# A change to a kernel

A Trainium2 kernel in raw Bass. Each change is traced through the code before it is run; then its result is given, and at the end why.

## The inputs

From the reference program:

~~~python
kernel_name = 'mk_conv_seq_d1_conv_nchw256_3f3193'
_drawn_inputs = setup_inputs
def setup_inputs(seed: int = 0):
    np.random.seed(seed)
    _w = jnp.asarray
    def _rec_inputs():
        import jax
        import jax.numpy as jnp
        _gk = jax.random.key(seed)
        x = -0.0002023 + 1 * jax.random.normal(jax.random.fold_in(_gk, 1), (32, 256, 28, 28), jnp.float32)
        return x
    x = _rec_inputs()
    def _L0_conv_setup():
        import jax, jax.numpy as jnp
        import numpy as np
        KH = KW = 9
        PAD = KH // 2
        NUM_LEVELS = 2
        ANG_LEVELS = 6
        FACBASE = 2
        NBINS = NUM_LEVELS * ANG_LEVELS
        BH, BW = (4, 3)
        EPS = 1e-05
        DN = ('NCHW', 'OIHW', 'NCHW')
        def _logpolar_masks():
            masks = np.zeros((NBINS, 1, KH, KW), np.float32)
            cy, cx = (KH // 2, KW // 2)
            two_pi = 2.0 * np.pi
            for i in range(KH):
                for j in range(KW):
                    dy, dx = (i - cy, j - cx)
                    r = np.hypot(dy, dx)
                    if r < 1.0:
                        continue
                    lev = int(np.floor(np.log(r) / np.log(FACBASE)))
                    lev = min(max(lev, 0), NUM_LEVELS - 1)
                    th = np.arctan2(dy, dx) % two_pi
                    ang = min(int(th / (two_pi / ANG_LEVELS)), ANG_LEVELS - 1)
                    masks[lev * ANG_LEVELS + ang, 0, i, j] = 1.0
            cnt = masks.sum(axis=(1, 2, 3), keepdims=True)
            return masks / np.maximum(cnt, 1.0)
        _MASKS = _logpolar_masks()
        def log_pooling(x):
            B, C, H, W = x.shape
            k = jnp.asarray(_MASKS, dtype=x.dtype)
            y = jax.lax.conv_general_dilated(x.reshape(B * C, 1, H, W), k, (1, 1), [(PAD, PAD), (PAD, PAD)], dimension_numbers=DN)
            y = y.reshape(B, C, BH, BW, H, W)
            y = y.transpose(0, 1, 4, 2, 5, 3)
            return y.reshape(B, C, BH * H, BW * W)
        key = jax.random.key(seed)
        ks = jax.random.split(key, 4)
        B, C, H, W = (32, 256, 28, 28)
        return {'x': jax.random.normal(ks[0], (B, C, H, W), jnp.float32), 'w_conv1': jax.random.normal(ks[1], (C, C, BH, BW), jnp.float32) * 0.02, 'w_center': jax.random.normal(ks[2], (C, C, 1, 1), jnp.float32) * 0.05, 'b_center': jax.random.normal(ks[3], (C,), jnp.float32) * 0.01, 'gamma': jnp.ones((C,), jnp.float32), 'beta': jnp.zeros((C,), jnp.float32)}
    _L0_conv_all = _L0_conv_setup()
    _L0_conv_in = {k: v for k, v in _L0_conv_all.items() if k in ('w_conv1', 'w_center', 'b_center', 'gamma', 'beta', )}
    del _L0_conv_all
    return {
        "x": x,
        "L0_conv_w_conv1": _L0_conv_in["w_conv1"],
        "L0_conv_w_center": _L0_conv_in["w_center"],
        "L0_conv_b_center": _L0_conv_in["b_center"],
        "L0_conv_gamma": _L0_conv_in["gamma"],
        "L0_conv_beta": _L0_conv_in["beta"],
    }
def setup_inputs(seed=0):
    import zlib
    import numpy as np
    out = dict(_drawn_inputs(seed))
    spreads = {'L0_conv_gamma': (1.0, 0.2), 'L0_conv_beta': (0.0, 0.1)}
    factors = {}
    for name, (base, spread) in spreads.items():
        noise = np.random.default_rng([zlib.crc32(name.encode()), seed]).standard_normal(out[name].shape)
        drawn = base * np.exp(spread * noise) if base else spread * noise
        out[name] = jnp.asarray(drawn.astype(out[name].dtype))
    for name, factor in factors.items():
        out[name] = (out[name] * factor).astype(out[name].dtype)
    return out
~~~

## The kernel

This version passes the check below.

~~~python
from contextlib import ExitStack
import concourse.bass as bass
import numpy as np
from concourse import mybir
def conv_bn_relu_program(nc, x, w_bins, w_center, b_center, gamma, beta, out, y_dram):
    F32 = mybir.dt.float32
    F32R = mybir.dt.float32r
    ALU = mybir.AluOpType
    ACT = mybir.ActivationFunctionType
    AXIS_X = mybir.AxisListType.X
    IMAGES, CHANNELS, H, W = x.shape
    P = 128
    CH = CHANNELS // P
    HW = H * W
    U = W // 2
    HALF = U * H
    EPS = 1e-5
    PAIRS = IMAGES // 2
    CENTER, BELOW, BELOW_LEFT, ABOVE, ABOVE_RIGHT, PAIR_BELOW, PAIR_ABOVE, RIGHT, LEFT, FIRST_POOLED = range(10)
    PLANES = [((0, H), (2, W)),
              ((0, H), (0, W - 2)),
              ((0, H), (0, W - 2)),
              ((0, H), (2, W)),
              ((0, H - 2), (0, W)),
              ((2, H), (0, W))]
    POOLED = len(PLANES)
    PLANE = H * (W - 2)
    TAPS = FIRST_POOLED + POOLED
    GROUPS = [(0, 3, 1.0, 0), (3, 5, -1.0, 0), (5, 7, 1.0, 0),
              (7, 9, 1.0 / 2, 1), (9, 11, 1.0 / 14, 2), (11, 15, 1.0 / 11, 3)]
    GROUP_OF_POOLED = {0: 4, 2: 5}
    LOADS = [(1, 0, 4), (7, 4, 2), (9, 6, 2), (11, 8, 4)]
    SPLIT_SLOTS = 6
    SUM_SLOTS = 4
    RING, LATE, LATEST = 2, 2, 3
    TAIL = 1 + RING + LATE + LATEST + LATE
    ROUNDS, REST = divmod(IMAGES, TAIL)
    BANKS = [[0, 2], [4, 0]]
    SHARED = [0, 1]
    COMMON = 6
    x_img = x.rearrange("n (p c) h w -> n p c (h w)", p=P)
    out_img = out.rearrange("n (p c) h w -> n p (c h w)", p=P)
    w_bins_v = w_bins.rearrange("(p c) k o -> p c k o", p=P)
    w_center_v = w_center.rearrange("(p c) o -> p c o", p=P)
    ctx = ExitStack()
    with ctx:
        def sb(name, shape, dt=F32):
            return ctx.enter_context(nc.sbuf_tensor(name, shape, dt))
        def sem(name):
            return ctx.enter_context(nc.semaphore(name))
        with ExitStack() as weights:
            w_hi, w_lo = [], []
            for c in range(CH):
                for kind, split in (("hi", w_hi), ("lo", w_lo)):
                    split.append(weights.enter_context(
                        nc.sbuf_tensor(f"w_{kind}{c}", [P, TAPS, CHANNELS], F32R)))
        late = sb("late", [P, CH * LATE, TAPS * CHANNELS])
        with ExitStack() as pieces:
            pieces_size = [0]
            def piece_of(name, shape):
                pieces_size[0] += -(-int(np.prod(shape[1:])) // 8) * 8
                return pieces.enter_context(nc.sbuf_tensor(name, shape, F32))
            x_pad = piece_of("x_pad", [P, W + 4, H + 2])
            row2 = piece_of("row2", [P, W + 3, H + 8])
            row3 = piece_of("row3", [P, W + 2, H + 3])
            row3v = piece_of("row3v", [P, W + 2, H + 5])
            box3 = piece_of("box3", [P, W + 2, H + 4])
            box4 = piece_of("box4", [P, W + 2, H + 3])
            ends = piece_of("ends", [P, W, H + 4])
            pooled = piece_of("pooled", [P, SUM_SLOTS, PLANE])
        latest = sb("latest", [P, pieces_size[0]])[:, 0:LATEST * 2 * CH * HW]\
            .rearrange("p (d b c f) -> p d b c f", d=LATEST, b=2, c=CH)
        x_stage = sb("x_stage", [P, CH, HW])
        x_hi = sb("x_hi", [P, CH, W, H + 2], F32R)
        x_lo = sb("x_lo", [P, CH, W, H + 2], F32R)
        d_hi = sb("d_hi", [P, W + 1, H + 2], F32R)
        d_lo = sb("d_lo", [P, W + 1, H + 2], F32R)
        v_hi = sb("v_hi", [P, W, H + 1], F32R)
        v_lo = sb("v_lo", [P, W, H + 1], F32R)
        def over_slots(first, rows, cols):
            flat = pooled[:, :, :].rearrange("p a f -> p (a f)")
            return flat[:, first * PLANE:first * PLANE + rows * cols].rearrange("p (w h) -> p w h", h=cols)
        d_sum = [over_slots(2 * c, W + 1, H) for c in range(CH)]
        v_sum = [over_slots(2 - 2 * c, W, H + 1) for c in range(CH)]
        pooled_hi = sb("pooled_hi", [P, SPLIT_SLOTS, PLANE], F32R)
        pooled_lo = sb("pooled_lo", [P, SPLIT_SLOTS, PLANE], F32R)
        common = sb("common", [P, CH, U, H])
        y_stage = sb("y_stage", [P, CH, HW])
        w_stage = sb("w_stage", [P, CH, TAPS, CHANNELS])
        ring = w_stage[:, :, :, :].rearrange("p c k o -> p (c k o)")[:, 0:RING * 2 * CH * HW]\
            .rearrange("p (d b c f) -> p d b c f", d=RING, b=2, c=CH)
        def late_slot(k):
            both = late[:, k, 0:2 * CH * HW].rearrange("p (b c f) -> p b c f", b=2, c=CH)
            return both[:, 0], both[:, 1]
        slots = [(y_stage, x_stage)] + [(ring[:, d, 0], ring[:, d, 1]) for d in range(RING)]\
            + [late_slot(k) for k in range(LATE)] + [(latest[:, k, 0], latest[:, k, 1]) for k in range(LATEST)]\
            + [late_slot(LATE + k) for k in range(LATE)]
        pivot_stats = sb("pivot_stats", [P, CH, 2, 6])
        pivot_moments = sb("pivot_moments", [P, CH, 2])
        minus_pivot = sb("minus_pivot", [P, CH])
        sums = sb("sums", [P, 2, CH, IMAGES])
        totals = sb("totals", [P, 2, CH])
        square = sb("square", [P, CH])
        mean = sb("mean", [P, CH])
        bias = sb("bias", [P, CH])
        gam = sb("gam", [P, CH])
        bet = sb("bet", [P, CH])
        var = sb("var", [P, CH])
        std = sb("std", [P, CH])
        rstd = sb("rstd", [P, CH])
        newton = sb("newton", [P, CH])
        bn_scale = sb("bn_scale", [P, CH])
        bn_shift = sb("bn_shift", [P, CH])
        acc = ctx.enter_context(nc.psum_tensor("acc", [P, 8, 512], F32))
        params_loaded = sem("params_loaded")
        w_loaded = [[sem(f"w_loaded{c}{g}") for g in range(len(LOADS))] for c in range(CH)]
        w_pairs_ready = sem("w_pairs_ready")
        w_hi_ready = sem("w_hi_ready")
        w_lo_ready = sem("w_lo_ready")
        borders_zeroed = sem("borders_zeroed")
        x_loaded = [sem(f"x_loaded{c}") for c in range(CH)]
        x_pad_ready = sem("x_pad_ready")
        x_hi_ready = sem("x_hi_ready")
        x_lo_ready = sem("x_lo_ready")
        d_sum_ready = sem("d_sum_ready")
        d_hi_ready = sem("d_hi_ready")
        d_lo_ready = sem("d_lo_ready")
        windows_done = sem("windows_done")
        v_sum_ready = sem("v_sum_ready")
        v_hi_ready = sem("v_hi_ready")
        v_lo_ready = sem("v_lo_ready")
        row2_ready = sem("row2_ready")
        row3_ready = sem("row3_ready")
        row3v_ready = sem("row3v_ready")
        box3_ready = sem("box3_ready")
        box4_ready = sem("box4_ready")
        ends_ready = sem("ends_ready")
        pooled_ready = sem("pooled_ready")
        pooled_hi_ready = sem("pooled_hi_ready")
        pooled_lo_ready = sem("pooled_lo_ready")
        pooled_done = sem("pooled_done")
        common_copied = sem("common_copied")
        banks_taken = sem("banks_taken")
        pivot_ready = sem("pivot_ready")
        y_measured = sem("y_measured")
        y_saved = sem("y_saved")
        bn_chain = sem("bn_chain")
        var_ready = sem("var_ready")
        std_ready = sem("std_ready")
        bn_ready = sem("bn_ready")
        tail_loaded = [sem(f"tail_loaded{d}") for d in range(TAIL)]
        scaled = sem("scaled")
        relu_done = sem("relu_done")
        stored = [sem(f"stored{d}") for d in range(TAIL)]
        BORDERS = 18
        KINDS = 2
        MOMENTS = KINDS * CH
        BANKS_FREE = 3
        COMMON_FREE = 1
        def wait_from_one(engine, semaphore, count):
            if isinstance(count, int) and count <= 0:
                return
            engine.wait_ge(semaphore, count)
        def plane_size(m):
            (h0, h1), (w0, w1) = PLANES[m]
            return (h1 - h0) * (w1 - w0)
        def tail_image(round_, d):
            return TAIL * round_ + d - 1
        block = ctx.enter_context(nc.Block())
        @block.gpsimd
        def _(pool):
            n = 0
            for edge in (std[:, :], x_pad[:, 0:2, :], x_pad[:, W + 2:W + 4, :], x_pad[:, 2:W + 2, 0:H + 2:H + 1],
                         x_hi[:, 0, :, 0:H + 2:H + 1], x_lo[:, 0, :, 0:H + 2:H + 1],
                         x_hi[:, 1, :, 0:H + 2:H + 1], x_lo[:, 1, :, 0:H + 2:H + 1],
                         d_hi[:, :, 0:H + 2:H + 1], d_lo[:, :, 0:H + 2:H + 1],
                         row2[:, :, :],
                         row3[:, :, 0:1], row3[:, :, H + 1:H + 3],
                         row3v[:, :, 0:2], row3v[:, :, H + 3:H + 5],
                         box3[:, :, 0:H + 4:H + 3],
                         ends[:, :, 0:2], ends[:, :, H + 2:H + 4]):
                if edge.dtype == F32R:
                    edge = edge.bitcast(F32)
                nc.gpsimd.memset(edge, 0.0).then_inc(borders_zeroed, 1)
                n += 1
            assert n == BORDERS
        @block.sync
        def _(sp):
            def load_set(image, c):
                sp.dma_start(x_stage[:, c],
                             x_img[bass.ds(image, 1), :, c].rearrange("n p f -> p (n f)"))\
                    .then_inc(x_loaded[c], 16)
            def load_weights(c):
                sp.dma_start(w_stage[:, c, CENTER, :], w_center_v[:, c, :]).then_inc(w_loaded[c][0], 16)
                for g, (tap, first, count) in enumerate(LOADS):
                    sp.dma_start(w_stage[:, c, tap:tap + count, :], w_bins_v[:, c, first:first + count, :])\
                        .then_inc(w_loaded[c][g], 16)
            def image_steps(image, first=False, last=False):
                if not last:
                    for c in range(CH):
                        sp.wait_ge(x_lo_ready, 2 * image + c + 1)
                        load_set(image + 1, c)
                if not first:
                    sp.wait_ge(banks_taken, 2 * image + BANKS_FREE)
                    sp.dma_start(y_dram[bass.ds(image - 1, 1)].rearrange("n p f -> p (n f)"),
                                 y_stage[:, :, :].rearrange("p c f -> p (c f)")).then_inc(y_saved, 16)
            def tail_load(round_, d):
                y_slot, x_slot = slots[d]
                image = tail_image(round_, d)
                sp.dma_start(y_slot[:, :, :].rearrange("p c f -> p (c f)"),
                             y_dram[bass.ds(image, 1)].rearrange("n p f -> p (n f)"))\
                    .then_inc(tail_loaded[d], 16)
                sp.dma_start(x_slot[:, :, :].rearrange("p c f -> p (c f)"),
                             x_img[bass.ds(image, 1)].rearrange("n p c f -> p (n c f)"))\
                    .then_inc(tail_loaded[d], 16)
            def reload(round_, d):
                sp.wait_ge(stored[d], 16 * round_)
                tail_load(round_, d)
            load_set(0, 0)
            load_weights(0)
            load_set(0, 1)
            load_weights(1)
            for dst, src in ((bias, b_center), (gam, gamma), (bet, beta)):
                sp.dma_start(dst[:, :], src).then_inc(params_loaded, 16)
            image_steps(0, first=True)
            with sp.Fori(1, IMAGES - 1) as image:
                image_steps(image)
            sp.wait_ge(y_saved, 16 * TAIL)
            sp.wait_ge(w_lo_ready, CH * len(GROUPS))
            for d in range(1, 1 + RING):
                tail_load(0, d)
            image_steps(IMAGES - 1, last=True)
            sp.wait_ge(pooled_done, POOLED * (2 * IMAGES - 1))
            for d in range(1 + RING, 1 + RING + LATE):
                tail_load(0, d)
            sp.wait_ge(pooled_lo_ready, 2 * POOLED * IMAGES)
            for d in range(1 + RING + LATE, TAIL - LATE):
                tail_load(0, d)
            sp.wait_ge(pooled_done, POOLED * 2 * IMAGES)
            for d in range(TAIL - LATE, TAIL):
                tail_load(0, d)
            sp.wait_ge(y_saved, 16 * (IMAGES - 1))
            with sp.Fori(1, ROUNDS) as round_:
                for d in range(TAIL):
                    reload(round_, d)
            for d in range(REST):
                reload(ROUNDS, d)
            for d in range(TAIL):
                sp.wait_ge(stored[d], 16 * (ROUNDS + (d < REST)))
        @block.scalar
        def _(act):
            def split_weights(c, groups):
                for g in groups:
                    a, b, factor, load = GROUPS[g]
                    act.wait_ge(w_loaded[c][load], 32 if load == 0 else 16)
                    if a == PAIR_BELOW:
                        act.wait_ge(w_pairs_ready, c + 1)
                    nc.scalar.activation(w_hi[c][:, a:b, :], w_stage[:, c, a:b, :], ACT.Copy,
                                         scale=factor).then_inc(w_hi_ready, 1)
            def spread_x(s, c, image):
                act.wait_ge(x_loaded[c], 16 * (image + 1))
                x_in = x_stage[:, c].rearrange("p (h w) -> p w h", w=W)
                nc.scalar.activation(x_pad[:, 2:W + 2, 1:H + 1], x_in, ACT.Copy).then_inc(x_pad_ready, 1)
                wait_from_one(act, windows_done, s - 1)
                nc.scalar.activation(x_hi[:, c, :, 1:H + 1], x_in, ACT.Copy).then_inc(x_hi_ready, 1)
            def split_pooled(n, k):
                size = plane_size(k % POOLED)
                wait_from_one(act, pooled_done, n - SPLIT_SLOTS + 1)
                act.wait_ge(pooled_ready, n + 1)
                nc.scalar.activation(pooled_hi[:, k % SPLIT_SLOTS, 0:size], pooled[:, k % SUM_SLOTS, 0:size],
                                     ACT.Copy).then_inc(pooled_hi_ready, 1)
            def measure(image, o):
                act.wait_ge(banks_taken, 2 * (image + 1) + BANKS_FREE)
                act.wait_ge(pivot_ready, 1)
                act.wait_ge(common_copied, image + 1 + COMMON_FREE)
                used_up = common[:, :, :, :].rearrange("p c u h -> p (c u h)")
                for kind, function in enumerate((ACT.Identity, ACT.Square)):
                    wait_from_one(act, y_measured, MOMENTS * image + KINDS * o + kind)
                    nc.scalar.activation(used_up, y_stage[:, o], function, bias=minus_pivot[:, o:o + 1],
                                         accum_out=sums[:, kind, o, bass.ds(image, 1)]).then_inc(y_measured, 1)
            def image_steps(image, first=False, last=False):
                for c in range(CH):
                    s = 2 * image + c
                    n = POOLED * s
                    k = POOLED * c
                    wait_from_one(act, windows_done, s)
                    act.wait_ge(d_sum_ready, s + 1)
                    nc.scalar.activation(d_hi[:, :, 1:H + 1], d_sum[c], ACT.Copy).then_inc(d_hi_ready, 1)
                    act.wait_ge(v_sum_ready, s + 1)
                    nc.scalar.activation(v_hi[:, :, :], v_sum[c], ACT.Copy).then_inc(v_hi_ready, 1)
                    if c == 1 and not first:
                        measure(image - 1, 1)
                    if first and c == 0:
                        split_weights(0, [3, 4, 5])
                    split_pooled(n, k)
                    split_pooled(n + 1, k + 1)
                    if first and c == 0:
                        split_weights(1, [0, 1, 2])
                    if not (last and c == CH - 1):
                        spread_x(s + 1, 1 - c, image + c)
                    for m in range(2, POOLED - 1):
                        split_pooled(n + m, k + m)
                    if c == CH - 1:
                        act.wait_ge(windows_done, s + 1)
                        wait_from_one(act, y_measured, MOMENTS * image)
                        nc.scalar.activation(common[:, :, :, :].rearrange("p c u h -> p c (u h)"),
                                             acc[:, COMMON:COMMON + CH, 0:HALF], ACT.Copy)\
                            .then_inc(common_copied, 1)
                    if first and c == 0:
                        split_weights(1, [3, 4, 5])
                    split_pooled(n + POOLED - 1, k + POOLED - 1)
                    if c == 0 and not first:
                        measure(image - 1, 0)
            def store(round_, d):
                image = IMAGES - 1 if isinstance(round_, int) and round_ == d == 0 else tail_image(round_, d)
                act.dma_start(out_img[bass.ds(image, 1)].rearrange("n p f -> p (n f)"),
                              slots[d][1][:, :, :].rearrange("p c f -> p (c f)")).then_inc(stored[d], 16)
            def tail_round(round_, count):
                for d in range(count):
                    turn = round_ * TAIL + d
                    x_slot = slots[d][1]
                    for o in range(CH):
                        act.wait_ge(scaled, CH * turn + o + 1)
                        nc.scalar.activation(x_slot[:, o], x_slot[:, o], ACT.Relu,
                                             bias=bn_shift[:, o:o + 1]).then_inc(relu_done, 1)
                    act.wait_ge(relu_done, CH * (turn + 1))
                    store(round_, d)
            act.sem_inc(common_copied, COMMON_FREE)
            act.wait_ge(borders_zeroed, 1)
            nc.scalar.activation(std[:, :], std[:, :], ACT.Sqrt)
            act.wait_ge(borders_zeroed, BORDERS)
            spread_x(0, 0, 0)
            split_weights(0, [0, 1, 2])
            image_steps(0, first=True)
            with act.Fori(1, IMAGES - 1) as image:
                image_steps(image)
            image_steps(IMAGES - 1, last=True)
            for o in range(CH):
                measure(IMAGES - 1, o)
            act.wait_ge(var_ready, 1)
            nc.scalar.activation(std[:, :], var[:, :], ACT.Sqrt).then_inc(std_ready, 1)
            act.wait_ge(bn_ready, 1)
            tail_round(0, TAIL)
            with act.Fori(1, ROUNDS) as round_:
                tail_round(round_, TAIL)
            tail_round(ROUNDS, REST)
        @block.vector
        def _(dve):
            add = lambda out_, a, b: nc.vector.tensor_tensor(out_, a, b, ALU.add)
            sub = lambda out_, a, b: nc.vector.tensor_tensor(out_, a, b, ALU.subtract)
            chain = [0]
            def link(ins):
                chain[0] += 1
                ins.then_inc(bn_chain, 1)
                dve.wait_ge(bn_chain, chain[0])
            def pair_weights(c):
                dve.wait_ge(w_loaded[c][0], 32)
                add(w_stage[:, c, PAIR_BELOW:PAIR_ABOVE + 1, :], w_stage[:, c, BELOW:ABOVE_RIGHT + 1:2, :],
                    w_stage[:, c, BELOW + 1:ABOVE_RIGHT + 1:2, :]).then_inc(w_pairs_ready, 1)
            def split_weights(c, groups):
                for g in groups:
                    a, b, factor, _ = GROUPS[g]
                    dve.wait_ge(w_hi_ready, c * len(GROUPS) + g + 1)
                    nc.vector.scalar_tensor_tensor(
                        out=w_lo[c][:, a:b, :].rearrange("p k o -> p (k o)"),
                        in0=w_stage[:, c, a:b, :].rearrange("p k o -> p (k o)"), scalar=factor,
                        in1=w_hi[c][:, a:b, :].bitcast(F32).rearrange("p k o -> p (k o)"),
                        op0=ALU.mult, op1=ALU.subtract).then_inc(w_lo_ready, 1)
            def piece(source, left, top, m, dw, dh):
                (h0, h1), (w0, w1) = PLANES[m]
                return source[:, w0 + dw - left:w1 + dw - left, h0 + dh - top:h1 + dh - top]
            def box3_at(m, dw, dh):
                return piece(box3, -1, -2, m, dw, dh)
            def box4_at(m, dw, dh):
                return piece(box4, -1, -3, m, dw, dh)
            def row2_at(m, dw, dh):
                return piece(row2, -2, -4, m, dw, dh)
            def ends_at(m, dh):
                return piece(ends, 0, -2, m, 0, dh)
            def lo_of_pooled(n, k):
                size = plane_size(k % POOLED)
                dve.wait_ge(pooled_hi_ready, n + 1)
                sub(pooled_lo[:, k % SPLIT_SLOTS, 0:size], pooled[:, k % SUM_SLOTS, 0:size],
                    pooled_hi[:, k % SPLIT_SLOTS, 0:size].bitcast(F32)).then_inc(pooled_lo_ready, 1)
            def take_banks(image, parity):
                dve.wait_ge(pooled_done, 2 * POOLED * (image + 1))
                dve.wait_ge(common_copied, image + 1 + COMMON_FREE)
                wait_from_one(dve, y_saved, 16 * image)
                wait_from_one(dve, y_measured, MOMENTS * image)
                for o in (SHARED[parity], 1 - SHARED[parity]):
                    bank = BANKS[parity][o]
                    y_out = y_stage[:, o].rearrange("p (u q h) -> p q u h", q=2, h=H)
                    terms = common[:, o].rearrange("p (q u) h -> p q u h", q=1).to_broadcast([P, 2, U, H])
                    add(y_out, acc[:, bank:bank + 2, 0:HALF].rearrange("p q (u h) -> p q u h", h=H),
                        terms).then_inc(banks_taken, 1)
            def make_pivot():
                dve.wait_ge(banks_taken, 2 + BANKS_FREE)
                for o in range(CH):
                    for half in range(2):
                        link(nc.vector.bn_stats(pivot_stats[:, o, half, :],
                                                y_stage[:, o, half * HALF:(half + 1) * HALF]))
                for o in range(CH):
                    link(nc.vector.bn_aggr(pivot_moments[:, o, :],
                                           pivot_stats[:, o].rearrange("p a b -> p (a b)")))
                nc.vector.tensor_scalar(minus_pivot[:, :], pivot_moments[:, :, 0], -1.0, None, ALU.mult)\
                    .then_inc(pivot_ready, 1)
            def image_steps(image, parity, first=False, second=False):
                for c in range(CH):
                    s = 2 * image + c
                    n = POOLED * s
                    k = POOLED * c
                    def pooled_sum(m, a, b):
                        wait_from_one(dve, pooled_lo_ready, n + m - SUM_SLOTS + 1)
                        if m == 0:
                            dve.wait_ge(d_lo_ready, s + 1)
                        if m == 2:
                            dve.wait_ge(v_lo_ready, s + 1)
                        (_, _), (w0, w1) = PLANES[m]
                        slot = pooled[:, (k + m) % SUM_SLOTS, 0:plane_size(m)]
                        add(slot.rearrange("p (w h) -> p w h", w=w1 - w0), a, b).then_inc(pooled_ready, 1)
                    dve.wait_ge(x_hi_ready, s + 1)
                    sub(x_lo[:, c, :, 1:H + 1], x_stage[:, c].rearrange("p (h w) -> p w h", w=W),
                        x_hi[:, c, :, 1:H + 1].bitcast(F32)).then_inc(x_lo_ready, 1)
                    if first and c == 0:
                        pair_weights(0)
                        split_weights(0, [0, 1, 2])
                    wait_from_one(dve, pooled_ready, n)
                    dve.wait_ge(x_pad_ready, s + 1)
                    add(row2[:, 1:2 + W, 4:4 + H], x_pad[:, 1:2 + W, 1:1 + H],
                        x_pad[:, 2:3 + W, 1:1 + H]).then_inc(row2_ready, 1)
                    wait_from_one(dve, pooled_lo_ready, n - 2)
                    sub(d_sum[c][:, 0:W + 1:2, :], x_pad[:, 1:2 + W:2, 1:1 + H], x_pad[:, 2:3 + W:2, 1:1 + H])
                    sub(d_sum[c][:, 1:W:2, :], x_pad[:, 3:3 + W:2, 1:1 + H], x_pad[:, 2:2 + W:2, 1:1 + H])\
                        .then_inc(d_sum_ready, 1)
                    wait_from_one(dve, pooled_lo_ready, n)
                    add(v_sum[c], x_pad[:, 2:2 + W, 0:H + 1], x_pad[:, 2:2 + W, 1:H + 2])\
                        .then_inc(v_sum_ready, 1)
                    dve.wait_ge(row2_ready, s + 1)
                    add(row3[:, :, 1:1 + H], row2[:, 0:2 + W, 4:4 + H], x_pad[:, 2:4 + W, 1:1 + H])\
                        .then_inc(row3_ready, 1)
                    dve.wait_ge(d_hi_ready, s + 1)
                    sub(d_lo[:, :, 1:H + 1], d_sum[c], d_hi[:, :, 1:H + 1].bitcast(F32))\
                        .then_inc(d_lo_ready, 1)
                    if first and c == 0:
                        split_weights(0, [3])
                    add(ends[:, :, 2:2 + H], x_pad[:, 0:W, 1:1 + H], x_pad[:, 4:4 + W, 1:1 + H])\
                        .then_inc(ends_ready, 1)
                    dve.wait_ge(row3_ready, s + 1)
                    add(row3v[:, :, 2:3 + H], row3[:, :, 0:1 + H], row3[:, :, 1:2 + H])\
                        .then_inc(row3v_ready, 1)
                    dve.wait_ge(v_hi_ready, s + 1)
                    sub(v_lo[:, :, :], v_sum[c], v_hi[:, :, :].bitcast(F32)).then_inc(v_lo_ready, 1)
                    if first and c == 0:
                        split_weights(0, [4, 5])
                        pair_weights(1)
                    if c == 0 and not first:
                        take_banks(image - 1, 1 - parity)
                    dve.wait_ge(row3v_ready, s + 1)
                    add(box4[:, :, :], row3v[:, :, 0:3 + H], row3v[:, :, 2:5 + H]).then_inc(box4_ready, 1)
                    add(box3[:, :, 1:3 + H], row3v[:, :, 1:3 + H], row3[:, :, 1:3 + H])\
                        .then_inc(box3_ready, 1)
                    dve.wait_ge(box4_ready, s + 1)
                    pooled_sum(0, box4_at(0, -3, -3), row2_at(0, -4, -4))
                    pooled_sum(1, box4_at(1, 3, 0), row2_at(1, 3, 4))
                    dve.wait_ge(box3_ready, s + 1)
                    pooled_sum(2, box3_at(2, 3, -2), row2_at(2, 3, -4))
                    lo_of_pooled(n, k)
                    pooled_sum(3, box3_at(3, -3, 2), row2_at(3, -4, 4))
                    lo_of_pooled(n + 1, k + 1)
                    dve.wait_ge(ends_ready, s + 1)
                    pooled_sum(4, box3_at(4, 0, 3), ends_at(4, 4))
                    lo_of_pooled(n + 2, k + 2)
                    pooled_sum(5, box3_at(5, 0, -3), ends_at(5, -4))
                    for m in range(3, POOLED):
                        lo_of_pooled(n + m, k + m)
                    if first and c == 0:
                        split_weights(1, range(len(GROUPS)))
                    if second and c == 0:
                        make_pivot()
            dve.sem_inc(banks_taken, BANKS_FREE)
            dve.wait_ge(borders_zeroed, BORDERS)
            image_steps(0, 0, first=True)
            image_steps(1, 1, second=True)
            with dve.Fori(1, PAIRS) as pair:
                image_steps(2 * pair, 0)
                image_steps(2 * pair + 1, 1)
            take_banks(IMAGES - 1, 1)
            dve.wait_ge(y_measured, MOMENTS * IMAGES)
            link(nc.vector.reduce_sum(totals[:, :, :], sums[:, :, :, :], AXIS_X))
            link(nc.vector.tensor_scalar(totals[:, :, :], totals[:, :, :], 1.0 / (IMAGES * HW), None, ALU.mult))
            link(nc.vector.tensor_tensor(square[:, :], totals[:, 0, :], totals[:, 0, :], ALU.mult))
            link(sub(var[:, :], totals[:, 1, :], square[:, :]))
            nc.vector.tensor_scalar(var[:, :], var[:, :], 0.0, EPS, ALU.max, ALU.add).then_inc(var_ready, 1)
            dve.wait_ge(params_loaded, 48)
            dve.wait_ge(pivot_ready, 1)
            link(sub(mean[:, :], totals[:, 0, :], minus_pivot[:, :]))
            link(add(mean[:, :], mean[:, :], bias[:, :]))
            link(sub(bn_shift[:, :], bias[:, :], mean[:, :]))
            dve.wait_ge(std_ready, 1)
            link(nc.vector.reciprocal(rstd[:, :], std[:, :]))
            link(nc.vector.tensor_tensor(newton[:, :], rstd[:, :], rstd[:, :], ALU.mult))
            link(nc.vector.tensor_tensor(newton[:, :], newton[:, :], var[:, :], ALU.mult))
            link(nc.vector.tensor_scalar(newton[:, :], newton[:, :], -0.5, 1.5, ALU.mult, ALU.add))
            link(nc.vector.tensor_tensor(rstd[:, :], rstd[:, :], newton[:, :], ALU.mult))
            link(nc.vector.tensor_tensor(bn_scale[:, :], rstd[:, :], gam[:, :], ALU.mult))
            link(nc.vector.tensor_tensor(bn_shift[:, :], bn_shift[:, :], bn_scale[:, :], ALU.mult))
            add(bn_shift[:, :], bn_shift[:, :], bet[:, :]).then_inc(bn_ready, 1)
            def scale_image(d):
                y_slot, x_slot = slots[d]
                for o in range(CH):
                    x_t = x_slot[:, o].rearrange("p (h w) -> p w h", w=W)
                    nc.vector.scalar_tensor_tensor(
                        out=x_t, in0=y_slot[:, o].rearrange("p (w h) -> p w h", h=H),
                        scalar=bn_scale[:, o:o + 1], in1=x_t, op0=ALU.mult, op1=ALU.add).then_inc(scaled, 1)
            def scale_loaded(round_, d):
                dve.wait_ge(tail_loaded[d], 32 * round_ if d == 0 else 32 * round_ + 32)
                scale_image(d)
            scale_image(0)
            for d in range(1, TAIL):
                scale_loaded(0, d)
            with dve.Fori(1, ROUNDS) as round_:
                for d in range(TAIL):
                    scale_loaded(round_, d)
            for d in range(REST):
                scale_loaded(ROUNDS, d)
        @block.tensor
        def _(pe):
            def products(c, o, tap, bank, hi, lo, us, hs, w0, h0, start=False, stop=False):
                outs = slice(o * P, (o + 1) * P)
                place = acc[:, bank, 0:HALF].rearrange("p (u h) -> p u h", h=H)[:, us[0]:us[1], hs[0]:hs[1]]
                hi_in, lo_in = (a[:, w0:w0 + 2 * (us[1] - us[0]) - 1:2, h0:h0 + hs[1] - hs[0]]
                                for a in (hi, lo))
                nc.tensor.matmul(place, w_hi[c][:, tap, outs], hi_in, start=start, stop=False)
                nc.tensor.matmul(place, w_lo[c][:, tap, outs], hi_in, start=False, stop=False)
                return nc.tensor.matmul(place, w_hi[c][:, tap, outs], lo_in, start=False, stop=stop)
            ALL_U, ALL_H = (0, U), (0, H)
            with pe.Fori(0, PAIRS) as pair:
                for parity in range(2):
                    image = 2 * pair + parity
                    for c in range(CH):
                        s = 2 * image + c
                        start = c == 0
                        def weights_split(g):
                            pe.wait_ge(w_lo_ready, c * len(GROUPS) + g + 1)
                        weights_split(0)
                        pe.wait_ge(x_lo_ready, s + 1)
                        xs = (x_hi[:, c], x_lo[:, c])
                        if c == 0:
                            pe.wait_ge(banks_taken, 2 * image - 2 + BANKS_FREE)
                            pe.wait_ge(common_copied, image + COMMON_FREE)
                        for o in (1 - SHARED[parity], SHARED[parity]):
                            even = BANKS[parity][o]
                            odd = even + 1
                            shared = o == SHARED[parity]
                            if c == 0 and shared:
                                pe.wait_ge(banks_taken, 2 * image - 1 + BANKS_FREE)
                            products(c, o, CENTER, even, *xs, ALL_U, ALL_H, 0, 1, start=start)
                            products(c, o, CENTER, odd, *xs, ALL_U, ALL_H, 1, 1, start=start)
                            if not shared:
                                weights_split(2)
                            products(c, o, PAIR_BELOW, COMMON + o, *xs, ALL_U, ALL_H, 0, 2, start=start)
                            products(c, o, PAIR_ABOVE, COMMON + o, *xs, ALL_U, ALL_H, 1, 0, stop=not start)
                            if not shared:
                                pe.wait_ge(d_lo_ready, s + 1)
                            products(c, o, BELOW_LEFT, even, d_hi, d_lo, ALL_U, ALL_H, 0, 2)
                            products(c, o, BELOW, odd, d_hi, d_lo, ALL_U, ALL_H, 1, 2)
                            products(c, o, ABOVE, even, d_hi, d_lo, ALL_U, ALL_H, 1, 0)
                            products(c, o, ABOVE_RIGHT, odd, d_hi, d_lo, ALL_U, ALL_H, 2, 0)
                            if not shared:
                                weights_split(3)
                                pe.wait_ge(v_lo_ready, s + 1)
                            products(c, o, RIGHT, even, v_hi, v_lo, ALL_U, ALL_H, 1, 1)
                            products(c, o, RIGHT, odd, v_hi, v_lo, (0, U - 1), ALL_H, 2, 1)
                            products(c, o, LEFT, even, v_hi, v_lo, (1, U), ALL_H, 1, 0)
                            last = products(c, o, LEFT, odd, v_hi, v_lo, ALL_U, ALL_H, 0, 0)
                        last.then_inc(windows_done, 1)
                        for m, (hs, (w0, w1)) in enumerate(PLANES):
                            if m in GROUP_OF_POOLED:
                                weights_split(GROUP_OF_POOLED[m])
                            slot = (POOLED * c + m) % SPLIT_SLOTS
                            hi, lo = (a[:, slot, 0:plane_size(m)].rearrange("p (w h) -> p w h", w=w1 - w0)
                                      for a in (pooled_hi, pooled_lo))
                            us = (w0 // 2, w1 // 2)
                            pe.wait_ge(pooled_lo_ready, POOLED * s + m + 1)
                            for o in range(CH):
                                for q in range(2):
                                    last = products(c, o, FIRST_POOLED + m, BANKS[parity][o] + q, hi, lo,
                                                    us, hs, q, 0, stop=(c == CH - 1 and m == POOLED - 1))
                            last.then_inc(pooled_done, 1)
def kernel(x, L0_conv_w_conv1, L0_conv_w_center, L0_conv_b_center, L0_conv_gamma, L0_conv_beta):
    import numpy as np
    import concourse.bacc as bacc
    from concourse import mybir
    from concourse.bass_utils import run_bass_kernel_spmd
    images, channels, height, width = x.shape
    order = [1, 2, 4, 5, 0, 3, 9, 6, 11, 8, 7, 10]
    w = np.asarray(L0_conv_w_conv1)
    bins = w.shape[2] * w.shape[3]
    halves = np.arange(channels).reshape(128, -1).T.reshape(-1)
    w_bins = np.ascontiguousarray(
        w.reshape(channels, channels, bins).transpose(1, 2, 0)[:, order][:, :, halves])
    w_center = np.ascontiguousarray(
        np.asarray(L0_conv_w_center).reshape(channels, channels).transpose(1, 0)[:, halves])
    def per_partition(v):
        return np.ascontiguousarray(np.asarray(v).reshape(128, -1))
    arrays = {
        "x": np.ascontiguousarray(x),
        "w_bins": w_bins,
        "w_center": w_center,
        "b_center": per_partition(L0_conv_b_center),
        "gamma": per_partition(L0_conv_gamma),
        "beta": per_partition(L0_conv_beta),
    }
    nc = bacc.Bacc("TRN2", target_bir_lowering=False, num_devices=1)
    f32 = mybir.dt.float32
    args = [nc.dram_tensor(name, a.shape, f32, kind="ExternalInput").ap() for name, a in arrays.items()]
    out = nc.dram_tensor("out", (images, channels, height, width), f32, kind="ExternalOutput").ap()
    y_dram = nc.dram_tensor("y_dram", (images, 128, channels // 128 * height * width), f32,
                            kind="Internal").ap()
    conv_bn_relu_program(nc, *args, out, y_dram)
    result = run_bass_kernel_spmd(nc, [arrays], core_ids=[0])
    return result.results[0]["out"]
~~~

## The check

Each version is built for the chip and then run in the instruction-level simulator with its race detector on. The run must end, and the outputs must be finite and agree with the reference within bounds. A version can fail by a data race, a semaphore race, a deadlock, NaN or inf, wrong values, a read of memory that it has not written, or a refusal by the build. The simulator fills memory that was never written with NaN and refuses most reads of bytes that still belong to an earlier tile.

## Change 1, to the kernel above

~~~diff
--- before.py
+++ after.py
@@ -29,6 +29,7 @@
     GROUPS = [(0, 3, 1.0, 0), (3, 5, -1.0, 0), (5, 7, 1.0, 0),
               (7, 9, 1.0 / 2, 1), (9, 11, 1.0 / 14, 2), (11, 15, 1.0 / 11, 3)]
     GROUP_OF_POOLED = {0: 4, 2: 5}
+    DVE_GROUPS = 3
     LOADS = [(1, 0, 4), (7, 4, 2), (9, 6, 2), (11, 8, 4)]
     SPLIT_SLOTS = 6
     SUM_SLOTS = 4
@@ -114,9 +115,11 @@
         acc = ctx.enter_context(nc.psum_tensor("acc", [P, 8, 512], F32))
         params_loaded = sem("params_loaded")
         w_loaded = [[sem(f"w_loaded{c}{g}") for g in range(len(LOADS))] for c in range(CH)]
-        w_pairs_ready = sem("w_pairs_ready")
+        w_pairs_ready = [sem(f"w_pairs_ready{c}") for c in range(CH)]
         w_hi_ready = sem("w_hi_ready")
+        w_scaled = sem("w_scaled")
         w_lo_ready = sem("w_lo_ready")
+        w_lo_rest_ready = sem("w_lo_rest_ready")
         borders_zeroed = sem("borders_zeroed")
         x_loaded = [sem(f"x_loaded{c}") for c in range(CH)]
         x_pad_ready = sem("x_pad_ready")
@@ -164,6 +167,12 @@
         def plane_size(m):
             (h0, h1), (w0, w1) = PLANES[m]
             return (h1 - h0) * (w1 - w0)
+        def pair_weights(engine, c):
+            engine.wait_ge(w_loaded[c][0], 32)
+            engine.tensor_tensor(w_stage[:, c, PAIR_BELOW:PAIR_ABOVE + 1, :],
+                                 w_stage[:, c, BELOW:ABOVE_RIGHT + 1:2, :],
+                                 w_stage[:, c, BELOW + 1:ABOVE_RIGHT + 1:2, :], ALU.add)\
+                .then_inc(w_pairs_ready[c], 1)
         def tail_image(round_, d):
             return TAIL * round_ + d - 1
         block = ctx.enter_context(nc.Block())
@@ -184,6 +193,19 @@
                 nc.gpsimd.memset(edge, 0.0).then_inc(borders_zeroed, 1)
                 n += 1
             assert n == BORDERS
+            pair_weights(nc.gpsimd, 1)
+            scalings = 0
+            for c in range(CH):
+                for g in range(DVE_GROUPS if c == 0 else 0, len(GROUPS)):
+                    a, b, factor, _ = GROUPS[g]
+                    pool.wait_ge(w_hi_ready, c * len(GROUPS) + g + 1)
+                    unsplit = w_stage[:, c, a:b, :]
+                    if factor != 1.0:
+                        nc.gpsimd.tensor_scalar(unsplit, unsplit, factor, None, ALU.mult).then_inc(w_scaled, 1)
+                        scalings += 1
+                        pool.wait_ge(w_scaled, scalings)
+                    nc.gpsimd.tensor_tensor(w_lo[c][:, a:b, :], unsplit, w_hi[c][:, a:b, :].bitcast(F32),
+                                            ALU.subtract).then_inc(w_lo_rest_ready, 1)
         @block.sync
         def _(sp):
             def load_set(image, c):
@@ -226,7 +248,8 @@
             with sp.Fori(1, IMAGES - 1) as image:
                 image_steps(image)
             sp.wait_ge(y_saved, 16 * TAIL)
-            sp.wait_ge(w_lo_ready, CH * len(GROUPS))
+            sp.wait_ge(w_lo_ready, DVE_GROUPS)
+            sp.wait_ge(w_lo_rest_ready, CH * len(GROUPS) - DVE_GROUPS)
             for d in range(1, 1 + RING):
                 tail_load(0, d)
             image_steps(IMAGES - 1, last=True)
@@ -254,7 +277,7 @@
                     a, b, factor, load = GROUPS[g]
                     act.wait_ge(w_loaded[c][load], 32 if load == 0 else 16)
                     if a == PAIR_BELOW:
-                        act.wait_ge(w_pairs_ready, c + 1)
+                        act.wait_ge(w_pairs_ready[c], 1)
                     nc.scalar.activation(w_hi[c][:, a:b, :], w_stage[:, c, a:b, :], ACT.Copy,
                                          scale=factor).then_inc(w_hi_ready, 1)
             def spread_x(s, c, image):
@@ -292,10 +315,9 @@
                         measure(image - 1, 1)
                     if first and c == 0:
                         split_weights(0, [3, 4, 5])
+                        split_weights(1, range(len(GROUPS)))
                     split_pooled(n, k)
                     split_pooled(n + 1, k + 1)
-                    if first and c == 0:
-                        split_weights(1, [0, 1, 2])
                     if not (last and c == CH - 1):
                         spread_x(s + 1, 1 - c, image + c)
                     for m in range(2, POOLED - 1):
@@ -306,8 +328,6 @@
                         nc.scalar.activation(common[:, :, :, :].rearrange("p c u h -> p c (u h)"),
                                              acc[:, COMMON:COMMON + CH, 0:HALF], ACT.Copy)\
                             .then_inc(common_copied, 1)
-                    if first and c == 0:
-                        split_weights(1, [3, 4, 5])
                     split_pooled(n + POOLED - 1, k + POOLED - 1)
                     if c == 0 and not first:
                         measure(image - 1, 0)
@@ -353,11 +373,7 @@
                 chain[0] += 1
                 ins.then_inc(bn_chain, 1)
                 dve.wait_ge(bn_chain, chain[0])
-            def pair_weights(c):
-                dve.wait_ge(w_loaded[c][0], 32)
-                add(w_stage[:, c, PAIR_BELOW:PAIR_ABOVE + 1, :], w_stage[:, c, BELOW:ABOVE_RIGHT + 1:2, :],
-                    w_stage[:, c, BELOW + 1:ABOVE_RIGHT + 1:2, :]).then_inc(w_pairs_ready, 1)
-            def split_weights(c, groups):
+            def lo_of_weights(c, groups):
                 for g in groups:
                     a, b, factor, _ = GROUPS[g]
                     dve.wait_ge(w_hi_ready, c * len(GROUPS) + g + 1)
@@ -422,8 +438,8 @@
                     sub(x_lo[:, c, :, 1:H + 1], x_stage[:, c].rearrange("p (h w) -> p w h", w=W),
                         x_hi[:, c, :, 1:H + 1].bitcast(F32)).then_inc(x_lo_ready, 1)
                     if first and c == 0:
-                        pair_weights(0)
-                        split_weights(0, [0, 1, 2])
+                        pair_weights(nc.vector, 0)
+                        lo_of_weights(0, range(DVE_GROUPS))
                     wait_from_one(dve, pooled_ready, n)
                     dve.wait_ge(x_pad_ready, s + 1)
                     add(row2[:, 1:2 + W, 4:4 + H], x_pad[:, 1:2 + W, 1:1 + H],
@@ -441,8 +457,6 @@
                     dve.wait_ge(d_hi_ready, s + 1)
                     sub(d_lo[:, :, 1:H + 1], d_sum[c], d_hi[:, :, 1:H + 1].bitcast(F32))\
                         .then_inc(d_lo_ready, 1)
-                    if first and c == 0:
-                        split_weights(0, [3])
                     add(ends[:, :, 2:2 + H], x_pad[:, 0:W, 1:1 + H], x_pad[:, 4:4 + W, 1:1 + H])\
                         .then_inc(ends_ready, 1)
                     dve.wait_ge(row3_ready, s + 1)
@@ -450,9 +464,6 @@
                         .then_inc(row3v_ready, 1)
                     dve.wait_ge(v_hi_ready, s + 1)
                     sub(v_lo[:, :, :], v_sum[c], v_hi[:, :, :].bitcast(F32)).then_inc(v_lo_ready, 1)
-                    if first and c == 0:
-                        split_weights(0, [4, 5])
-                        pair_weights(1)
                     if c == 0 and not first:
                         take_banks(image - 1, 1 - parity)
                     dve.wait_ge(row3v_ready, s + 1)
@@ -473,8 +484,6 @@
                     pooled_sum(5, box3_at(5, 0, -3), ends_at(5, -4))
                     for m in range(3, POOLED):
                         lo_of_pooled(n + m, k + m)
-                    if first and c == 0:
-                        split_weights(1, range(len(GROUPS)))
                     if second and c == 0:
                         make_pivot()
             dve.sem_inc(banks_taken, BANKS_FREE)
@@ -541,7 +550,10 @@
                         s = 2 * image + c
                         start = c == 0
                         def weights_split(g):
-                            pe.wait_ge(w_lo_ready, c * len(GROUPS) + g + 1)
+                            if c == 0 and g < DVE_GROUPS:
+                                pe.wait_ge(w_lo_ready, g + 1)
+                            else:
+                                pe.wait_ge(w_lo_rest_ready, c * len(GROUPS) + g + 1 - DVE_GROUPS)
                         weights_split(0)
                         pe.wait_ge(x_lo_ready, s + 1)
                         xs = (x_hi[:, c], x_lo[:, c])
~~~

### Trace

1. Hunks in order.
 - Adds the constant `DVE_GROUPS = 3`.
 - Semaphores: `w_pairs_ready` becomes a list of two; `w_scaled` and `w_lo_rest_ready` are new.
 - `pair_weights(engine, c)` becomes a shared helper that adds taps of `w_stage[:, c]` into taps 5 and 6.
 - Pool, after its memsets: pairs c=1, then computes `w_lo` for c=0 g=3..5 and c=1 g=0..5, scaling `w_stage` in place where the factor is not 1.
 - SP: the wait before the ring loads becomes `w_lo_ready` 3 and `w_lo_rest_ready` 12-3=9.
 - ACT: waits on `w_pairs_ready[c]` at 1; all six c=1 splits move ahead of the first `split_pooled`.
 - DVE: keeps only pair c=0 and `w_lo` for c=0 g=0..2; loses the other groups and pair c=1.
 - PE: `weights_split` chooses between the two lo semaphores.

2. Pairing. Reads are taps `1:5:2` = 1,3 and `2:5:2` = 2,4; the write is taps 5,6, shape [128, 2, 256] on all sides. `engine.wait_ge(w_loaded[c][0], 32)` takes the center DMA (16) and the DMA of taps 1..4 (16), and only the full sum meets 32. The other loads write taps 7..14, never 5 or 6. ACT group 2 (taps 5,6) waits `w_pairs_ready[c]` at 1, and each list entry has a single increment: DVE for c=0, Pool for c=1. With the old single semaphore, two engines could have met count 1 in either order; the list removes that ambiguity.

3. Order of `w_hi_ready`. ACT emits c=0 [0,1,2], then in the first image c=0 [3,4,5], then c=1 0..5. Counts 1..12 therefore stand for c*6+g+1. DVE waits 1, 2, 3. Pool waits 4, 5, 6 and then 7..12. All twelve increments come from one engine, and the skill gives ACT a strict FIFO queue.

4. Does the in-place scaling destroy a value still needed? For c=0 g=3 (taps 7,8, factor 1/2) the reader is ACT, finished at count 4, which Pool waits on. For c=1 g=1 (taps 3,4, factor -1) ACT is finished at count 8. The other reader of raw taps 3,4 is Pool's own pair c=1. Count 8 does not imply that pairing, because ACT waits on the pair only for group 2. The pairing does precede this scaling on Pool, though, with three `w_scaled` waits (1, 2, 3 from c=0 groups 3..5) between them. An instruction later than the pairing must complete before those waits pass.

 The Trainium skill's GPSIMD page warns that consecutive Pool instructions are no barrier between Q7 cores. Here each core reads and writes only its own 16 partitions: pairing, scaling and subtraction are all partition-aligned over 128. A core starts instruction N+1 after its own share of N, so the stale cross-core read does not arise.

5. Scaling followed by subtraction on Pool. The scaled bytes are read next. `pool.wait_ge(w_scaled, scalings)` stands between, with `scalings` running 1,2,3 for c=0 and 4 (g=1), 5,6,7 (g=3..5) for c=1. Groups 0 and 2 of c=1 have factor 1.0 and skip scaling. For group 2 the raw data are Pool's own pair output; count 9 from ACT follows `w_pairs_ready[1]`, so completion of the pair is waited for. `w_lo` = factor*w - `w_hi`, the same formula that the DVE `scalar_tensor_tensor` used, and ACT's `scale=factor` matches it.

6. Are the Pool operands legal? All are in SBUF; `w_hi` is read through `bitcast(F32)`, the output `w_lo` is F32R, and the others are F32 with shape [128, taps, 256]. No PSUM operand appears. The memsets bitcast their F32R edges on Pool, which raises whether an F32R output is accepted there. No printed rule refuses it for `tensor_tensor`, DVE writes F32R outputs with the same op, and the output declares the dtype that the matmul needs. The Trainium skill does not say more about F32R producers, so a residual doubt remains. `tensor_scalar` with an immediate and `None` has the form already used on DVE.

7. PE counts. c=0: g=0 and 2 wait `w_lo_ready` 1 and 3; g=3, 4, 5 wait the rest semaphore at 1, 2, 3. c=1: g=0 waits 6+1-3=4, g=2 waits 6, g=3 waits 7, g=4 waits 8, g=5 waits 9. Pool's increments are c=0 g=3,4,5 = 1,2,3 and then c=1 = 4..9. They match. Group 1 is covered by the wait for g=2 ahead of ABOVE. BELOW_LEFT and BELOW (taps 1..2, group 0) and ABOVE (taps 3..4) come after `weights_split(2)` of the non-shared channel half, which is issued first. `w_hi` is covered through ACT to DVE (c=0 g=0..2) or Pool (the rest) to PE.

8. Can the first image deadlock? SP issues every weight load before any wait on `x_lo_ready`. ACT: `spread_x`, c=0 g=0..2 (g=2 needs DVE's pair c=0). DVE reaches that after `x_lo` on `x_hi_ready` 1, which ACT has already given. ACT then needs `d_sum_ready` and `v_sum_ready`; DVE passes `lo_of_weights` on counts 1..3 and supplies both. ACT then runs c=0 g=3..5 and c=1 all, whose only foreign need is Pool's pair c=1, which waits on DMA alone. Meanwhile DVE runs to `lo_of_pooled(0)`, waiting on `pooled_hi_ready` 1, which follows ACT's splits. After its pair, Pool needs only `w_hi_ready` from other engines. PE needs Pool and DVE results. No cycle closes. On later images the setup waits are already met.

9. DVE's removed blocks. Their waits were `w_hi_ready` 4..12 and `w_loaded[1][0]`, touching only weight buffers. The remaining neighbours keep their own waits: `row3_ready` before `row3v`, `v_hi_ready` before `v_lo`, `row3v_ready` before `box4`, `d_lo_ready` before `pooled_sum(0)` overwrites `d_sum`. `spread_x(1)` overwrites `x_pad` only after `pooled_ready` 2, later on DVE than every read of `x_pad`. Nothing there leaned on the lost waits.

10. Reuse of `w_stage` by the ring loads. SP waits 3 and 9. DVE's last `w_stage` access precedes `w_lo_ready` 3; Pool's last access precedes 9; ACT's reads precede both through `w_hi_ready`. `late` overlays `w_hi`/`w_lo`, and its loads still follow `pooled_done`, by which point PE has waited for every Pool write of those weights. `w_lo` is not in SBUF anywhere the Pool memsets write.

11. Weighing. No race, cycle or miscount survives the trace. The riskiest access is Pool's in-place scaling of c=1 taps 3,4, ordered against ACT by `pool.wait_ge(w_hi_ready, c * len(GROUPS) + g + 1)` and against Pool's own pairing by the earlier `w_scaled` waits. The remaining uncertainty is the build's view of an F32R output on Pool. The forecast is a pass.

Verdict before the run: it passes the check (chance of passing: 84 in 100).

### Result

The version passed the check.

## Why change 1 passed

A near version failed with a semaphore race:

~~~text
SemaphoreRace: Pool (I-71) increments semaphore 109:w_pairs_ready from 1 to 2 and is not ordered after Activation (I-319)'s wait for it >= 1, which can be met by DVE (I-917) (incremented it to 1) and also by this update: on hardware the wait may pass after either.
~~~

From that version to this one:

~~~diff
--- before.py
+++ after.py
@@ -116,5 +116,5 @@
         params_loaded = sem("params_loaded")
         w_loaded = [[sem(f"w_loaded{c}{g}") for g in range(len(LOADS))] for c in range(CH)]
-        w_pairs_ready = sem("w_pairs_ready")
+        w_pairs_ready = [sem(f"w_pairs_ready{c}") for c in range(CH)]
         w_hi_ready = sem("w_hi_ready")
         w_scaled = sem("w_scaled")
@@ -173,5 +173,5 @@
                                  w_stage[:, c, BELOW:ABOVE_RIGHT + 1:2, :],
                                  w_stage[:, c, BELOW + 1:ABOVE_RIGHT + 1:2, :], ALU.add)\
-                .then_inc(w_pairs_ready, 1)
+                .then_inc(w_pairs_ready[c], 1)
         def tail_image(round_, d):
             return TAIL * round_ + d - 1
@@ -278,5 +278,5 @@
                     act.wait_ge(w_loaded[c][load], 32 if load == 0 else 16)
                     if a == PAIR_BELOW:
-                        act.wait_ge(w_pairs_ready, c + 1)
+                        act.wait_ge(w_pairs_ready[c], 1)
                     nc.scalar.activation(w_hi[c][:, a:b, :], w_stage[:, c, a:b, :], ACT.Copy,
                                          scale=factor).then_inc(w_hi_ready, 1)
~~~

The easiest place to break was the pairing of taps 5 and 6, which the change divides between DVE (c=0) and Pool (c=1). The helper's own wait is on `w_loaded[c][0]` alone, and no wait ahead of it on either engine follows the other's pairing, so nothing orders Pool's against DVE's. `.then_inc(w_pairs_ready[c], 1)` with `act.wait_ge(w_pairs_ready[c], 1)` gives each half one semaphore with one increment, so each wait has one possible cause.

The near version kept one `w_pairs_ready`. Its message names Pool's increment from 1 to 2, not ordered after Activation's wait for >= 1, which DVE or Pool could meet. Had Pool come first, ACT would likely have read c=0 taps 5,6 before DVE wrote them (not run). The deciding rule is behind the message: an increment that could also meet a wait, but that the wait did not count, must be ordered after the wait or after the increments that the wait counted, and Pool's is ordered after neither.

In the original kernel the shared semaphore was safe: DVE made both increments, and `split_weights(0, [0, 1, 2])` waited for `w_hi_ready` 3, after ACT's first pair wait, before `pair_weights(1)`.

The other new risk, in-place scaling, is held by `w_hi_ready` (ACT has read the group) and `w_scaled` 1 to 7. PE's and SP's counts fit: 3 on `w_lo_ready`, 9 on `w_lo_rest_ready`.

On a chip. No chip run of this version is shown, and a pass in the simulator leaves that open.

The trace in hindsight. The forecast was right. Step 2 decided it: it saw that a single semaphore could meet count 1 from either engine and that the list closes this, as the near version's message confirms. Step 8's "whose only foreign need is Pool's pair c=1" is false: those ACT splits also wait on `w_loaded[c][load]`, at 32 for load 0 and 16 otherwise; SP issues those loads before any wait, so its conclusion stands. Step 10's "ACT's reads precede both through `w_hi_ready`" is too wide: `w_lo_ready` 3 follows only `w_hi_ready` 3, and of the two it is `w_lo_rest_ready` 9 that covers ACT's later reads of `w_stage`; SP waits on both, so that conclusion stands too. The pass settles, for the build and simulator, step 6's doubt about an F32R output on Pool.

To carry over. When one of two producers counted by a shared semaphore moves to another engine, check whether the later increment is still ordered after the earlier wait or after the increments that this wait counted; if it is ordered after neither, a semaphore per producer closes it.
